# A change to a kernel

A Trainium2 kernel in raw Bass. Each change is traced through the code before it is run; then its result is given, and at the end why.

## The inputs

The reference program's inputs, by name, type and shape:

~~~text
L0_attn_x: float32 [8, 512, 128]
L0_attn_w_qkv: float32 [384, 128]
L0_attn_w_proj: float32 [128, 128]
L0_attn_b_proj: float32 [128]
L0_ffn_gamma: float32 [128]
L0_ffn_beta: float32 [128]
L0_ffn_Wg: float32 [8, 128]
L0_ffn_W1: float32 [8, 128, 512]
L0_ffn_b1: float32 [8, 512]
L0_ffn_W2: float32 [8, 512, 128]
L0_ffn_b2: float32 [8, 128]
L0_c: float32 [8, 128]
L0_wmod: float32 [128, 768]
L1_attn_Wq: float32 [128, 128]
L1_attn_bq: float32 [128]
L1_attn_Wk: float32 [128, 128]
L1_attn_bk: float32 [128]
L1_attn_Wv: float32 [128, 1024]
L1_attn_bv: float32 [1024]
L1_attn_gamma: float32 [128]
L1_attn_beta: float32 [128]
L1_ffn_gate_w: float32 [8, 128]
L1_ffn_expert_w: float32 [8, 128, 128]
L1_c: float32 [8, 128]
L1_wmod: float32 [128, 768]
~~~

## The kernel

This version passes the check below. Parts that the changes do not touch are left out, as marked.

~~~python
import concourse.bass as bass
from concourse import mybir
from contextlib import ExitStack
f32 = mybir.dt.float32
bf16 = mybir.dt.bfloat16
i32 = mybir.dt.int32
ALU = mybir.AluOpType
ACT = mybir.ActivationFunctionType
AX = mybir.AxisListType
P = 128
B, S, D = 8, 512, 128
PAIRS = B // 2
NT = 2 * S // P
QL = S // NT
NC = S // P
EPS = 1e-5
E = 8
F = 512
FC = F // P
H0, DH0 = 16, 8
H1, DH1 = 8, 16
# ... lines 22 to 24 left out
HEADS, GROUPS = B * H1, 2 * B
TILES = 2 * NT + E - 1
# ... lines 27 to 33 stand in the diff
    return range(4 * g, min(4 * g + 4, TILES))
def plan():
    ops, last = {}, {}
    def op(eng, kind, i, j, length, *after, take=None, give=None):
        key = eng, kind, i, j
        deps = [a if len(a) == 2 else (a, 0.0) for a in after if a]
        if (eng, kind) in last:
            deps.append((last[eng, kind], 0.0))
        last[eng, kind] = key
        ops[key] = (length, deps, take, give)
        return key
    def of(eng, kind, i=0, j=0, lag=0.0):
        return ((eng, kind, i, j), lag)
    def ring(ok, eng, kind, i=0, j=0, lag=0.0):
        return of(eng, kind, i, j, lag) if ok else None
    PE, ACT, DVE, POOL, SP = "PE", "ACT", "DVE", "POOL", "SP"
    START = {PE: 7.0, ACT: 7.0, DVE: 9.0, POOL: 9.0, SP: 20.0}
# ... lines 51 to 58 stand in the diff
            op(ACT, "pm", l, k, 1.1, of(PE, "pm", l, k), give=("pm", l, k))
    op(DVE, "ps", 0, 0, 2.7, of(ACT, "pm", 0, 1))
    op(DVE, "ps", 1, 0, 2.0, of(ACT, "pm", 0, 1), ring(True, DVE, "apr"))
# ... lines 62 to 70 stand in the diff
    def own_norm(kind, i, *after):
        op(DVE, kind, i, 0, 2.6, *after)
        op(POOL, kind, i, 0, 1.8, of(DVE, kind, i, lag=.1))
    for i in range(PAIRS):
        own_norm("an1", i, ring(i, DVE, "an2", i - 1))
        op(DVE, "an2", i, 0, 2.2, of(POOL, "an1", i, lag=.1), ring(i, PE, "aot", i - 1), ring(i, DVE, "apr", i - 1))
# ... lines 77 to 83 stand in the diff
            op(PE, "akv", i, j, 1.0, of(ACT, "atr", i), take="pair")
            op(ACT, "akv", i, j, 1.8, of(PE, "akv", i, j), of(DVE, "aph", i), ring(i, PE, "akx", i - 1), give=("akv", i, j))
# ... lines 86 to 115 left out
        for T in range(TILES):
# ... lines 117 to 122 left out
                   ring(q > 1, PE, "bh", (q - 2) // TG, tiles_of((q - 2) % TG)[-1]), take="one")
                op(ACT, "bxt", i, g, .8, of(PE, "bxt", i, g),
                   ring(q > 1, PE, "bh", (q - 2) // TG, tiles_of((q - 2) % TG)[-1]), give=("bxt", i, g))
# ... lines 126 to 140 left out
    for p in range(PAIRS):
# ... lines 142 to 146 left out
        op(PE, "ctr", p, 0, 1.1, of(DVE, "cn4", p), take="pair")
        op(ACT, "ctr", p, 0, 1.5, of(PE, "ctr", p), ring(p, PE, "cpv", 2 * p - 1), ring(p, PE, "cpq", 2 * p - 1), ring(not p, PE, "apr", PAIRS - 1),
# ... lines 149 to 155 stand in the diff
            op(PE, "cpv", b, 0, 1.0, of(ACT, "ctr", p), take="pair")
# ... lines 157 to 163 stand in the diff
            for h in range(H1):
                n, gr = H1 * b + h, 2 * b + h // 4
# ... lines 166 to 182 left out
        for k in range(2):
            op(PE, "fin", p, k, 1.1, of(ACT, "pvo", 4 * p + 3), take="pair")
            op(DVE, "fin", p, k, 1.35, of(PE, "fin", p, k), ring(p, POOL, "fin", p - 1), of(DVE, "bcb", PAIRS - 1),
               give=("fin", p, k))
# ... lines 187 to 194 stand in the diff
        op(PE, "dtr", i, 0, 1.1, of(DVE, "dn2", i), take="pair")
        op(ACT, "dtr", i, 0, 2.0, of(PE, "dtr", i), ring(i > 1, PE, "dx", i - 2, NT - 1), ring(i > 1, PE, "dlg", i - 2), give=("dtr", i, 0))
# ... lines 197 to 206 left out
def arrange(ops, start):
# ... lines 208 to 210 left out
        for d, lag in deps:
# ... lines 212 to 226 left out
    vacant, count, use = {"pair": [0.0] * 2, "one": [0.0] * 3}, {"pair": [0] * 2, "one": [0] * 3}, {}
# ... lines 228 to 230 left out
    for _ in ops:
# ... lines 232 to 240 left out
        length, _, take, give = ops[k]
# ... lines 242 to 251 left out
        for u, lag in users[k]:
# ... lines 253 to 258 left out
        self.eng, self.sem, self.n = eng, sem, 0
    def count(self, ins):
        ins.then_inc(self.sem, 1)
        self.n += 1
# ... lines 263 to 267 left out
def build(nc, io, out):
    ctx = ExitStack()
    with ctx:
        ctx.enter_context(nc.allow_non_contiguous_dma(reason="small weights, laid out by columns once"))
        def sb(name, shape, dt=f32):
            return ctx.enter_context(nc.sbuf_tensor(name, shape, dt))
        def sem(name):
            return ctx.enter_context(nc.semaphore(name))
# ... lines 276 to 278 left out
        X = sb("X", [P, PAIRS * NT, D])
        modb = sb("modb", [P, 2, PAIRS, 4, D])
        identf = sb("identf", [P, P])
        identb = sb("identb", [P, P], bf16)
        mhalf = sb("mhalf", [P, NT])
        scales = sb("scales", [P, NT, 2])
# ... lines 285 to 299 stand in the diff
        dm2 = sb("dm2", [P, 1])
# ... lines 301 to 304 left out
        wa = sb("wa", [P, NT, D])
        xTa = sb("xTa", [P, NT * P])
        bufa = sb("bufa", [P, 6144])
        hb2 = sb("hb2", [P, 2, NT, D])
# ... lines 309 to 323 left out
        class Area:
            def __init__(self, base, size):
                self.base, self.size, self.o = base, size, 0
            def take(self, *shape):
                n = 1
                for k in shape:
                    n *= k
                x = self.base[:, self.o:self.o + n]
                self.o += n
                assert self.o <= self.size, (self.o, self.size)
                if len(shape) == 1:
# ... lines 335 to 341 stand in the diff
        hr = aa.take(2, NC, D)
# ... lines 343 to 354 left out
        ab = Area(bufb[:, :], BUFB)
        hs = ab.take(HR, FC, P)
        xq = ab.take(2, 4 * P)
        ys = ab.take(2, 4, D)
        xg = ab.take(3, 4, D)
# ... lines 360 to 367 stand in the diff
            gw[k] = ab.take(NT, E)
# ... lines 369 to 372 left out
        sq, pm = ab.take(E, E), ab.take(NT, E)
# ... lines 374 to 380 left out
        before, thr = ab.take(E, E), ab.take(24)
        b2_blocks, gates, gatesT = ab.take(NT, D), ab.take(NT, E), ab.take(P)
        ad = Area(bufb[:, :], BUFB)
        exp_raw = ad.take(E, D)
        expT = ad.take(E, D)
        zd = ad.take(NT, D)
        xTd = [ad.take(NT * P) for _ in range(2)]
# ... lines 388 to 394 left out
        stf = stk[:, :, :, :].rearrange("p k h n -> p (k h n)").bitcast(f32)
        cwide = stf[:, 0:1024].rearrange("p (l b q) -> p l b q", l=2, b=B)
# ... lines 397 to 425 stand in the diff
            sem("b_" + n) for n in ("z", "tr", "logits", "exp", "mask", "ranks",
                                    "tile_experts", "slots", "slots_turned", "hidden", "y", "combined", "gates", "gates_turned",
                                    "second_bias", "scattered"))
# ... lines 429 to 444 stand in the diff
            return modb[:, blk, pair, at, :].unsqueeze(1).broadcast_to([P, NT, D])
        def tiles(buf, pair):
            return buf[:, pair * NT:pair * NT + NT, :]
# ... lines 448 to 450 left out
        def psum(kind, i=0, j=0):
            cls, n, _ = USE[kind, i, j]
            return bank(2 * n, 2) if cls == "pair" else bank(4 + n)
        def freed(kind, i=0, j=0):
            cls, n, _ = USE[kind, i, j]
            return free[cls][n]
        def granted(pe, kind, i=0, j=0):
# ... lines 458 to 460 left out
        def emptied(eng, kind, i=0, j=0):
            cls, n, k = USE[kind, i, j]
            eng.wait_ge(free[cls][n], k + 1)
        def tokens4(ps, j):
# ... lines 465 to 502 stand in the diff
                    eng.wait_ge(b_et, i + 1)
# ... lines 504 to 511 stand in the diff
                    if j == 0:
# ... lines 513 to 528 left out
                        .then_inc(ys_out[q % 2], 16)
# ... lines 530 to 539 stand in the diff
                if kind == "cto":
# ... lines 541 to 545 left out
                if kind == "cst":
# ... lines 547 to 551 left out
                    for lo, js in ((0, 3), (3, 2), (5, 1)):
                        eng.dma_start(qst[i % 2][DH1 * lo:DH1 * (lo + js), :, :], rows(0, 0, js)).then_inc(s_in[i % 2], 16)
                    for at, k in enumerate((0, 0, 0, 1, 1, 2)):
                        eng.dma_start(kst[i % 2][DH1 * at:DH1 * at + DH1, :, :], rows(1, k, k + 1))\
# ... lines 556 to 562 stand in the diff
                        eng.dma_start(out[2 * i + bb].rearrange("(h q) d -> q h d", q=QL),
                                      X[QL * bb:QL * (bb + 1), NT * i:NT * (i + 1), :]).then_inc(d_out, 16)
            eng.wait_ge(d_out, 16 * B)
        @block.gpsimd
        def _(p):
# ... lines 568 to 607 left out
            for kind, i, j in ORDER["POOL"]:
# ... lines 609 to 623 left out
                if kind == "pk":
                    own.link(nc.gpsimd.memset(kpat, 0.0))
                    for k in range(2):
                        own.link(nc.gpsimd.affine_select(out=kpat, in_=kpat, compare_op=ALU.not_equal, fill=-1.0, base=-4 * k,
# ... lines 628 to 640 stand in the diff
                    p.wait_ge(a_z, i + 1)
# ... lines 642 to 644 left out
                if kind == "bsc":
                    if j == 0:
                        p.wait_ge(b_pos, i + 1)
                        p.wait_ge(b_z, i + 1)
                        if i == 0:
                            p.wait_ge(zx, 32)
# ... lines 651 to 679 left out
                if kind == "fin":
# ... lines 681 to 683 left out
                    tt(tiles(X, i), tiles(X, i), Fb[:, :, :], ALU.add).then_inc(c_x, 1)
                if kind == "dx":
                    n = NT * i + j
                    emptied(p, "dx", i, j)
                    if i:
                        p.wait_ge(d_x, i)
                    y = prod[:, n % 3]
                    own.link(tt(y[:, 0:4], y[:, 0:4], y[:, 4:8], ALU.add))
                    own.link(tt(y[:, 0:2], y[:, 0:2], y[:, 2:4], ALU.add))
# ... lines 693 to 717 stand in the diff
                    a.wait_ge(a_tr, i + 1)
                    if i:
                        a.wait_ge(a_pr, i)
                    for t in range(2):
                        for bb in range(2):
                            last = nc.scalar.activation(x4a[:, bb, 4 * t:4 * t + 4, :], tokens4(ps, t)[:, bb], ACT.Identity,
                                                        bias=colm[:, 0, 0, 2 * i + bb:2 * i + bb + 1],
                                                        scale=colm[:, 0, 1, 2 * i + bb:2 * i + bb + 1])
                    last.then_inc(freed(*it), 1)
                if kind == "aq":
# ... lines 728 to 730 left out
                    for bb in range(2):
                        a.wait_ge(a_q, 2 * i + bb + 1)
                        nc.scalar.activation(hq_e[:, bb, :], ps[:, S * bb:S * bb + S], ACT.Exp)
                        last = nc.scalar.activation(hr[:, bb].rearrange("p c d -> p (c d)"), ps[:, S * bb:S * bb + S], ACT.Relu)
                    last.then_inc(freed(*it), 1)
                if kind == "akv":
# ... lines 737 to 743 left out
                    nc.scalar.activation(hr[:, j], kv[:, :, 0:D], ACT.Relu).then_inc(freed(*it), 1)
                if kind == "aot":
                    a.wait_ge(a_oT, i + 1)
                    for bb in range(2):
                        last = nc.scalar.copy(oaT.rearrange("p (t b q) -> p b t q", b=2, t=NT)[:, bb],
                                              ps[:, 512 * bb:512 * bb + 512].rearrange("p (t q) -> p t q", t=NT))
# ... lines 750 to 762 stand in the diff
                    nc.scalar.activation(gw["p"], gw["l"], ACT.Exp).then_inc(b_ex, 1)
                if kind == "bgt":
# ... lines 765 to 767 left out
                    nc.scalar.copy(gatesT[0:NT * E, :], ps[0:NT * E, 0:P]).then_inc(freed(*it), 1)
                if kind == "bxt":
                    q, n = TG * i + j, P * len(tiles_of(j))
# ... lines 771 to 778 stand in the diff
                    if n >= HR:
# ... lines 780 to 786 stand in the diff
                    a.wait_ge(b_y, TILES * i + tiles_of(j)[-1] + 1)
                    if q >= 2:
                        a.wait_ge(ys_out[q % 2], 16 * (q // 2))
                    nc.scalar.copy(ys[:, q % 2, 0:m, :], psum("by", i, 4 * j)[:, 0:m * D].rearrange("p (t d) -> p t d", d=D))\
                        .then_inc(freed("by", i, 4 * j), 1)
                if kind == "ctr":
                    a.wait_ge(c_tr, i + 1)
                    if i == 0:
                        a.wait_ge(a_pr, PAIRS)
                    if i:
                        a.wait_ge(c_v, 2 * i)
                        a.wait_ge(c_qk, 4 * i)
# ... lines 799 to 809 stand in the diff
                        a.wait_ge(c_qk, 2 * i + t + 1)
                        nc.scalar.activation(terms[:, t, 0, :], ps[:, 512 * t:512 * t + 512], ACT.Identity,
                                             bias=bqk[:, t:t + 1]).then_inc(c_t1, 1)
                if kind == "mt":
# ... lines 814 to 817 left out
                    nc.scalar.copy(mT[:, i % 2, :], ps.bitcast(bf16)[0:12, 0:S]).then_inc(freed(*it), 1)
# ... lines 819 to 823 left out
                    a.dma_start(qst[b % 2][KS:KM, 4 * h:4 * h + 4, :],
                                mT[:, i % 2, :].unsqueeze(1).broadcast_to([12, 4, S])).then_inc(m_in[i % 2], 16)
                if kind == "ex":
                    if i == 0 and j == 0:
                        a.wait_ge(a_x, PAIRS)
# ... lines 829 to 838 left out
                if kind == "dtr":
# ... lines 840 to 844 left out
                    for t in range(2):
                        for bb in range(2):
                            last = nc.scalar.activation(x4[:, bb, 4 * t:4 * t + 4, :], tokens4(ps, t)[:, bb], ACT.Identity,
                                                        bias=colm[:, 1, 0, 2 * i + bb:2 * i + bb + 1],
                                                        scale=colm[:, 1, 1, 2 * i + bb:2 * i + bb + 1])
                    last.then_inc(freed(*it), 1)
        @block.vector
        def _(v):
# ... lines 853 to 919 left out
            for kind, i, j in ORDER["DVE"]:
                it = kind, i, j
                if it in USE and kind != "bgt":
                    ps = psum(*it)
                if kind == "pc":
                    v.wait_ge(s_mod_c, 1)
                    c4 = ps[:, 0:4 * B].rearrange("p (l j b) -> p l j b", l=2, j=2)
                    own.count(nc.vector.tensor_copy(colm[:, :, 0, :], c4[:, :, 0, :]))
                    nc.vector.tensor_scalar(colm[:, :, 1, :], c4[:, :, 1, :], 1.0, None, ALU.add).then_inc(freed(*it), 1)
                    emptied(v, "pc")
                    nc.vector.tensor_copy(dm2[:, :], half[:, 0:1]).then_inc(s_col, 1)
                if kind == "ps":
# ... lines 932 to 936 left out
                    nc.vector.tensor_copy(dm2[:, :], half[:, 0:1]).then_inc(s_pt, 1)
                if kind == "pvw":
                    v.wait_ge(ld["v"], 32)
                    own.count(nc.vector.tensor_reduce(wqkv1[:, 2, :], wv_raw, axis=AX.X, op=ALU.add))
                    nc.vector.tensor_reduce(bv1[:, :], bv_raw, axis=AX.X, op=ALU.add).then_inc(s_pv, 1)
                if kind == "an1":
                    v.wait_ge(ldx[i], 32)
                    own_stats(kind, i, tiles(X, i))
                if kind == "an2":
                    if i:
                        v.wait_ge(a_oT, i)
                    normalise("an1", i, tiles(X, i), za, a_z)
# ... lines 949 to 970 left out
                if kind == "anm":
# ... lines 972 to 980 left out
                    last.then_inc(freed(*it), 1)
                if kind == "apr":
                    xt = tiles(X, i)
                    v.wait_ge(s_pt, 1)
                    v.wait_ge(a_pr, i + 1)
                    tt(za, ps.rearrange("p (t d) -> p t d", t=NT), modrow(0, i, 2), ALU.mult).then_inc(freed(*it), 1)
# ... lines 987 to 989 left out
                if kind == "bn1":
                    v.wait_ge(a_x, i + 1)
                    own_stats(kind, i, tiles(X, i))
# ... lines 993 to 998 stand in the diff
                    own.link(tt(h, h, modrow(0, i, 4), ALU.mult))
# ... lines 1000 to 1006 left out
                if kind == "blm":
# ... lines 1008 to 1014 left out
                    tt(g["l"], lg, over_experts(g["m"]), ALU.subtract).then_inc(freed("blg", i), 1)
# ... lines 1016 to 1126 left out
                if kind == "fin":
                    if i:
                        v.wait_ge(c_x, i)
                    if i == 0:
                        v.wait_ge(b_cb, PAIRS)
# ... lines 1132 to 1134 left out
                    for hh in range(4):
                        last = tt(Fb[:, 4 * j + hh, :].rearrange("p (r k) -> p r k", r=8), t[:, :, hh, 0:DH1],
# ... lines 1137 to 1145 stand in the diff
                if kind == "dn2":
                    if i:
                        v.wait_ge(d_tr, i)
                    normalise("dn1", i, tiles(X, i), zd, d_z)
                if kind == "dlg":
                    v.wait_ge(d_lg, i + 1)
                    lg = ps[:, 0:NT * E].rearrange("p (t e) -> p t e", t=NT)
                    own.link(nc.vector.tensor_reduce(md, lg, axis=AX.X, op=ALU.max))
                    tt(wd_, lg, over_experts(md), ALU.is_ge).then_inc(freed(*it), 1)
# ... lines 1155 to 1158 left out
                if kind == "dx":
                    n = NT * i + j
                    v.wait_ge(d_mm, n + 1)
                    if n >= 3:
                        v.wait_ge(d_sum, n - 2)
                    tt(prod[:, n % 3], ps.rearrange("p (e d) -> p e d", e=E),
                       ohd[i % 2][:, j, :].unsqueeze(2).broadcast_to([P, E, D]), ALU.mult).then_inc(freed(*it), 1)
                if kind == "ds":
                    xt = tiles(X, i)
                    v.wait_ge(d_sum, NT * (i + 1))
                    own.link(tt(accd, accd, modrow(1, i, 5), ALU.mult))
                    tt(xt, xt, accd, ALU.add).then_inc(d_x, 1)
        @block.tensor
        def _(pe):
            pe.wait_ge(consts, 1)
            for kind, i, j in ORDER["PE"]:
                it = kind, i, j
# ... lines 1176 to 1178 left out
                if kind == "pc":
                    pe.wait_ge(ld["mod"], 32)
                    pe.wait_ge(s_wx, 1)
                    for l, js in enumerate(((0, 1), (3, 4))):
                        for k, m in enumerate(js):
# ... lines 1184 to 1194 stand in the diff
                        o = ps[:, 512 * (r % 2):512 * (r % 2) + 512]
                        if i == 0:
                            last = nc.tensor.matmul(o, lhs, wmod[:, 0, 2 * D:6 * D], start=True, stop=True)
                        else:
# ... lines 1199 to 1207 stand in the diff
                        last = nc.tensor.transpose(ps[:, P * t:P * t + P], za[:, t, :], identf[:, :])
# ... lines 1209 to 1215 stand in the diff
                            .then_inc(a_q, 1)
                if kind == "akv":
# ... lines 1218 to 1222 left out
                if kind == "akx":
                    for bb in range(2):
                        pe.wait_ge(a_pk, 2 * i + bb + 1)
# ... lines 1226 to 1249 left out
                if kind == "btr":
                    pe.wait_ge(b_z, i + 1)
                    for t in range(NT):
# ... lines 1253 to 1262 stand in the diff
                    if i == 0:
# ... lines 1264 to 1272 left out
                if kind == "bgt":
                    pe.wait_ge(b_gt, i + 1)
                    nc.tensor.transpose(ps[0:NT * E, 0:P], gates.rearrange("p t e -> p (t e)"), identf[:, :]).then_inc(b_gT, 1)
                if kind == "bgb":
                    if i == 0:
                        pe.wait_ge(ld["b2"], 16 * NT)
# ... lines 1279 to 1284 left out
                if kind == "bxt":
                    q = TG * i + j
                    pe.wait_ge(x_in[q % 3], 16 * (q // 3 + 1))
                    for t in range(len(tiles_of(j))):
                        last = nc.tensor.transpose(ps[:, P * t:P * t + P], xg[:, q % 3, t, :], identf[:, :])
                    last.then_inc(b_xt, 1)
# ... lines 1291 to 1308 stand in the diff
                    pe.wait_ge(c_z, i + 1)
                    for t in range(NT):
                        last = nc.tensor.transpose(ps[:, P * t:P * t + P], Hb[:, t, :], identf[:, :])
                    last.then_inc(c_tr, 1)
# ... lines 1313 to 1318 stand in the diff
                        nc.tensor.matmul(ps[:, S * t:S * t + S], wqkv1[:, t, :], xTcb, start=True, stop=True).then_inc(c_qk, 1)
# ... lines 1320 to 1357 left out
                if kind == "fin":
                    pe.wait_ge(c_ot, 4 * (i + 1))
                    for r in range(8):
# ... lines 1361 to 1371 stand in the diff
                        last = nc.tensor.transpose(ps[:, P * t:P * t + P], zd[:, t, :], identf[:, :])
                    last.then_inc(d_tr, 1)
# ... lines 1374 to 1395 stand in the diff
    from concourse import mybir as _mybir
# ... lines 1397 to 1404 stand in the diff
    build(nc, io, out)
    r = _run(nc, [arrays], core_ids=[0])
    return r.results[0]["out_0_dram"]
~~~

## The check

Each version is built for the chip and then run in the instruction-level simulator with its race detector on. The run must end, and the outputs must be finite and agree with the reference within bounds. A version can fail by a data race, a semaphore race, a deadlock, NaN or inf, wrong values, a read of memory that it has not written, or a refusal by the build. The simulator fills memory that was never written with NaN and refuses most reads of bytes that still belong to an earlier tile.

## Change 1, to the kernel above

~~~diff
--- before.py
+++ after.py
@@ -27,7 +27,8 @@
 TG = (TILES + 3) // 4
 HR = 6
 WR = 5
-W1ROW, W2ROW = F + FC, FC * D
+W2AT = F + FC
+ROW = W2AT + FC * D
 PR = 2
 BUFB = 17920
 def tiles_of(g):
@@ -51,8 +52,6 @@
     op(SP, "ldv", 0, 0, 15.0)
     op(PE, "pc", 0, 0, 1.9, take="pair")
     op(DVE, "pc", 0, 0, .5, of(PE, "pc"), give=("pc", 0, 0))
-    op(PE, "pw", 0, 0, 1.1, take="pair")
-    op(ACT, "pw", 0, 0, .6, of(PE, "pw"), give=("pw", 0, 0))
     for l in range(2):
         for k in range(2):
             op(PE, "pm", l, k, 3.4, of(DVE, "pc"), ring(l, DVE, "apr"), take="pair")
@@ -62,9 +61,6 @@
     op(DVE, "ps", 2, 0, 4.3, of(ACT, "pm", 1, 1), ring(True, DVE, "apr", 1))
     op(DVE, "pvw", 0, 0, 2.4, of(SP, "ldv", lag=10.0), ring(True, DVE, "apr", 1))
     op(POOL, "pk", 0, 0, 8.0, ring(True, POOL, "anx"))
-    op(POOL, "pb", 0, 0, 2.0, ring(True, POOL, "anx"))
-    op(PE, "pb", 0, 0, .6, of(POOL, "pb"), take="pair")
-    op(ACT, "pb", 0, 0, .3, of(PE, "pb"), give=("pb", 0, 0))
     def norm(kind, i, *after):
         op(DVE, kind, i, 0, 1.7, *after)
         op(POOL, kind, i, 0, 3.5, of(DVE, kind, i))
@@ -77,7 +73,7 @@
         op(POOL, "anx", i, 0, 3.0, of(DVE, "an2", i), of(DVE, "ps", 0), ring(i, POOL, "anx", i - 1))
         op(PE, "atr", i, 0, 1.1, of(DVE, "an2", i), take="pair")
         op(ACT, "atr", i, 0, 2.0, of(PE, "atr", i), of(DVE, "pc"), ring(i, PE, "apr", i - 1), give=("atr", i, 0))
-        op(PE, "aq", i, 0, 1.8, of(ACT, "atr", i), of(ACT, "pw"), take="pair")
+        op(PE, "aq", i, 0, 1.8, of(ACT, "atr", i), take="pair")
         op(ACT, "aq", i, 0, 2.4, of(PE, "aq", i), ring(i, PE, "anm", i - 1, 1), ring(i, DVE, "apk", i - 1, 1), give=("aq", i, 0))
         op(DVE, "aph", i, 0, 1.35, of(ACT, "aq", i))
         for j in range(2):
@@ -149,7 +145,7 @@
            give=("ctr", p, 0))
         for b in (2 * p, 2 * p + 1):
             op(PE, "cpq", b, 0, 1.8, of(ACT, "ctr", p), ring(not b, DVE, "pvw"), take="pair")
-            op(ACT, "cpq", b, 0, 1.4, of(PE, "cpq", b), of(ACT, "pb"), ring(b, SP, "cto", b - 1, lag=4.5))
+            op(ACT, "cpq", b, 0, 1.4, of(PE, "cpq", b), ring(b, SP, "cto", b - 1, lag=4.5))
             op(DVE, "cpq", b, 0, 1.5, of(ACT, "cpq", b), ring(b, POOL, "cpt", b - 1), ring(not b, SP, "ckp", lag=4.0),
                give=("cpq", b, 0))
             op(POOL, "cpt", b, 0, 3.3, of(DVE, "cpq", b), ring(b, SP, "cto", b - 1, lag=4.5))
@@ -157,7 +153,7 @@
             op(DVE, "cpv", b, 0, .8, of(PE, "cpv", b), ring(b > 2, PE, "pv", 2 * b - 5, NC - 1), ring(b == 2, DVE, "blm", PAIRS - 1),
                give=("cpv", b, 0))
             if not b:
-                op(SP, "ckp", 0, 0, 1.0, of(DVE, "bcb", 0), of(DVE, "pvw"), of(ACT, "pb"), of(DVE, "ps", 2), of(POOL, "pk"))
+                op(SP, "ckp", 0, 0, 1.0, of(DVE, "bcb", 0), of(DVE, "pvw"), of(DVE, "ps", 2), of(POOL, "pk"))
             op(SP, "cto", b, 0, .6, of(POOL, "cpt", b), ring(b, SP, "cst", b - 1, lag=8.0))
             op(SP, "cst", b, 0, 4.0, of(SP, "cto", b, lag=4.5), ring(b > 1, PE, "s2", 4 * (2 * b - 3) + NC - 1, 3),
                ring(not b, SP, "ckp"))
@@ -187,8 +183,7 @@
         op(POOL, "fin", p, 0, 4.9, of(DVE, "fin", p, 1))
         if p == 0:
             op(SP, "dl", 0, 0, .6, of(DVE, "bcb", PAIRS - 1))
-            op(PE, "dw", 0, 0, 1.1, of(SP, "dl", lag=6.0), take="pair")
-            op(DVE, "dw", 0, 0, 1.3, of(PE, "dw"), give=("dw", 0, 0))
+            op(DVE, "dw", 0, 0, 1.3, of(SP, "dl", lag=6.0))
         i = p
         norm("dn1", i, of(POOL, "fin", i), ring(i, DVE, "dn2", i - 1))
         op(DVE, "dn2", i, 0, 2.2, of(POOL, "dn1", i), ring(i, PE, "dtr", i - 1))
@@ -285,15 +280,10 @@
         half = sb("half", [P, NT])
         epst = sb("epst", [P, NT])
         prio = sb("prio", [P, E])
-        wgT = sb("wgT", [P, E])
-        gateT = sb("gateT", [P, E])
         colm = sb("colm", [P, 2, 2, B])
-        gam0 = sb("gam0", [P, 1])
-        bet0 = sb("bet0", [P, 1])
-        gam1 = sb("gam1", [P, 1])
-        bet1 = sb("bet1", [P, 1])
-        bqk_raw = sb("bqk_raw", [P, 2])
-        bqk = sb("bqk", [P, 2])
+        cols = sb("cols", [P, 2 * E + 6])
+        wgT, gateT, bqk = cols[:, 0:E], cols[:, E:2 * E], cols[:, 2 * E + 4:2 * E + 6]
+        gam0, bet0, gam1, bet1 = (cols[:, 2 * E + k:2 * E + k + 1] for k in range(4))
         wqkv1 = sb("wqkv1", [P, 3, D])
         bv1 = sb("bv1", [P, D])
         rd1 = sb("rd1", [P, 2, 8, 4])
@@ -335,7 +325,7 @@
                     return x
                 names = "abcdef"[:len(shape)]
                 return x.rearrange("p (%s) -> p %s" % (" ".join(names), " ".join(names)), **dict(zip(names, shape)))
-        wqkv_raw, wproj_raw, wqkvT, wprojT = wa[:, 0:3, :], wa[:, 3, :], wa[:, 4:7, :], wa[:, 7, :]
+        wqkvT, wprojT = wa[:, 4:7, :], wa[:, 7, :]
         aa = Area(bufa[:, :], 6144)
         k_e = aa.take(2, NC, D)
         hq_e = aa.take(2, S)
@@ -360,8 +350,7 @@
         yt = ab.take(2, NT, D)
         z2 = ab.take(NT, D)
         xTl = vv[:, 2].rearrange("p c h d -> p (c h d)")
-        w1s = ab.take(WR, W1ROW)
-        w2s = ab.take(WR, W2ROW)
+        ws = ab.take(WR, ROW)
         gw = {}
         at = ab.o
         for k in ("l", "p", "p2", "w", "oh1", "oh2"):
@@ -397,29 +386,25 @@
         wmod = stf[:, 1024:1024 + 1536].rearrange("p (l n) -> p l n", l=2)
         wv_raw = stf[:, 3072:4096].rearrange("p (o j) -> p o j", j=8)
         bv_raw = stf[:, 4096:5120].rearrange("p (o j) -> p o j", j=8)
-        wqk_raw = stf[:, 5120:5376].rearrange("p (t d) -> p t d", t=2)
-        identp = stf[:, 5376:5504]
-        zero = stf[:, 5504:5632]
-        cT, cs = (stf[:, 5632 + 16 * k:5648 + 16 * k].rearrange("p (l b) -> p l b", l=2) for k in range(2))
+        cT, cs = (stf[:, 5120 + 16 * k:5136 + 16 * k].rearrange("p (l b) -> p l b", l=2) for k in range(2))
+        zero = hb2[:, :, :, :].rearrange("p k t d -> p (k t d)")[:, 0:TILES * D // 2]
         hb = [stf[:, 6144:6144 + NT * D].rearrange("p (t d) -> p t d", t=NT), hb2[:, 0], hb2[:, 1], wa[:, :, :]]
         kpat = rest[0:12, :, :].rearrange("p t n -> p (t n)").bitcast(bf16).rearrange("p (h n) -> p h n", h=4)
         scr = yt[:, :, :, :].rearrange("p k t d -> p (k t d)")
         def dram(name, shape, dt=f32):
             return nc.dram_tensor(name, shape, dt, kind="Internal").ap()
-        w1d, w2d = dram("first_weights", [E, P, W1ROW]), dram("second_weights", [E, P, W2ROW])
         xs = [dram(f"slots_in{k}", [TILES * P, D]) for k in range(2)]
         yd = [dram(f"slots_out{k}", [TILES * P, D]) for k in range(2)]
         split = dram("split", [2, 3, P, S], bf16)
         own_v, own_p = sem("own_v"), sem("own_p")
-        ld = {k: sem("ld_" + k) for k in ("c", "mod", "w0", "wg", "w1", "v", "bc", "wd", "e", "b2")}
+        ld = {k: sem("ld_" + k) for k in ("c", "mod", "w0", "cols", "w1", "v", "bc", "e", "b2")}
         ldx = [sem(f"ld_x{k}") for k in range(PAIRS)]
         consts, s_kp, zx = sem("consts"), sem("pattern_made"), sem("slots_zeroed")
         stats_ready = {k: sem("stats_ready_" + k) for k in NORMS}
         rstd_ready = {k: sem("rstd_ready_" + k) for k in NORMS}
         free = {"pair": [sem(f"banks{k}_free") for k in range(2)], "one": [sem(f"bank{k}_free") for k in range(3)]}
-        (s_silu, s_wx, s_wT, s_mod, s_col, s_mod_c, s_pt, s_pv, s_wq, s_bq) = (
-            sem(n) for n in ("silu_exp", "c_wide", "weights_turned", "mod_in_psum", "mod_cols", "mod_cols_in_psum", "mod_done",
-                             "v_weights", "wq_in_place", "bias_turned"))
+        s_silu, s_wx, s_mod, s_col, s_mod_c, s_pt, s_pv = (
+            sem(n) for n in ("silu_exp", "c_wide", "mod_in_psum", "mod_cols", "mod_cols_in_psum", "mod_done", "v_weights"))
         (a_z, a_tr, a_q, a_pq, a_kv, a_pk, a_kvx, a_num, a_oT, a_pr, a_xb, a_x) = (
             sem("a_" + n) for n in ("z", "tr", "q", "phi_q", "kv", "phi_k", "kvx", "num", "oT", "proj", "biased", "x"))
         (b_z, b_tr, b_lg, b_ex, b_mask, b_rank, b_et, b_pos, b_xt, b_mm, b_y, b_cb, b_gt, b_gT, b_gb, sc_out) = (
@@ -429,16 +414,15 @@
         ga_in = [sem(f"b_gathered{k}") for k in range(4)]
         ys_out = [sem(f"b_y_stored{k}") for k in range(2)]
         x_in = [sem(f"b_slots_in{k}") for k in range(3)]
-        w1_in = [sem(f"b_first_weights_in{k}") for k in range(WR)]
-        w2_in = [sem(f"b_second_weights_in{k}") for k in range(WR)]
+        w_in = [sem(f"b_weights_in{k}") for k in range(WR)]
         (c_n2, c_h, c_z, c_tr, c_qk, c_v, c_t1, c_T, c_s1, c_mx, c_mt, c_s2x, c_pv, c_ot, c_fT, c_x, k_in) = (
             sem("c_" + n) for n in ("first_norm", "modulated", "z", "tr", "qk", "v", "term1", "terms", "scores",
                                     "maxsplit", "maxT", "scoresT", "pv", "out", "outT", "x", "pattern_in"))
         t_out = sem("c_terms_out")
         s_in = [sem(f"c_stacks_in{k}") for k in range(2)]
         m_in = [sem(f"c_max_in{k}") for k in range(2)]
-        d_z, d_wT, d_tr, d_lg, d_mm, d_sum, d_x, d_out = (
-            sem("d_" + n) for n in ("z", "weights_turned", "tr", "logits", "expert", "summed", "x", "out"))
+        d_z, d_w, d_tr, d_lg, d_mm, d_sum, d_x, d_out = (
+            sem("d_" + n) for n in ("z", "weights_made", "tr", "logits", "expert", "summed", "x", "out"))
         block = ctx.enter_context(nc.Block())
         def modrow(blk, pair, j):
             at = {(0, 2): 0, (0, 3): 1, (0, 4): 2, (0, 5): 3, (1, 0): 0, (1, 1): 1, (1, 2): 2, (1, 5): 3}[blk, j]
@@ -465,38 +449,23 @@
             return ps[:, 512 * j:512 * j + 512].rearrange("p (t b q) -> p b t q", t=4, b=2)
         @block.sync
         def _(eng):
-            for l, k in enumerate(("L0_c", "L1_c")):
-                eng.dma_start(cT[:, l, :], io[k].rearrange("b d -> d b")).then_inc(ld["c"], 16)
             def load_x(pair):
-                for bb in range(2):
-                    eng.dma_start(X[QL * bb:QL * (bb + 1), NT * pair:NT * (pair + 1), :],
-                                  io["L0_attn_x"][2 * pair + bb].rearrange("(h q) d -> q h d", q=QL)).then_inc(ldx[pair], 16)
+                eng.dma_start(tiles(X, pair), io["x"][pair]).then_inc(ldx[pair], 16)
             load_x(0)
             for l, k in enumerate(("L0_wmod", "L1_wmod")):
                 eng.dma_start(wmod[:, l, :], io[k]).then_inc(ld["mod"], 16)
+            eng.dma_start(cols[:, :], io["cols"]).then_inc(ld["cols"], 16)
             for pair in range(1, PAIRS):
                 load_x(pair)
-            eng.dma_start(wgT[:, :], io["L0_ffn_Wg"].rearrange("e d -> d e")).then_inc(ld["wg"], 16)
-            for t, k in ((gam0, "L0_ffn_gamma"), (bet0, "L0_ffn_beta"), (gam1, "L1_attn_gamma"), (bet1, "L1_attn_beta")):
-                eng.dma_start(t[:, :], io[k].unsqueeze(1)).then_inc(ld["wg"], 16)
-            eng.dma_start(w1d[:, :, 0:F], io["L0_ffn_W1"]).then_inc(ld["wd"], 16)
-            for c in range(FC):
-                eng.dma_start(w2d[:, :, D * c:D * c + D], io["L0_ffn_W2"][:, P * c:P * c + P, :]).then_inc(ld["wd"], 16)
-                eng.dma_start(w1d[:, :, F + c:F + c + 1], io["L0_ffn_b1"][:, P * c:P * c + P].unsqueeze(2))\
-                   .then_inc(ld["wd"], 16)
             eng.wait_ge(consts, 2)
+            for k in range(2):
+                eng.dma_start(xs[k].rearrange("(p t) d -> p (t d)", p=P).rearrange("p (h n) -> p h n", h=2),
+                              zero.unsqueeze(1).broadcast_to([P, 2, TILES * D // 2])).then_inc(zx, 16)
+            eng.dma_start(stf[:, 4096:5120], io["L1_attn_bv"].unsqueeze(0).broadcast_to([P, 8 * D])).then_inc(ld["v"], 16)
+            eng.dma_start(stf[:, 3072:4096], io["L1_attn_Wv"]).then_inc(ld["v"], 16)
+            eng.dma_start(wqkv1[:, 0:2, :], io["qk"]).then_inc(ld["w1"], 16)
             for t in range(NT):
                 eng.dma_start(b2_blocks[E * t:E * t + E, t, :], io["L0_ffn_b2"]).then_inc(ld["b2"], 16)
-            for k in range(2):
-                eng.dma_start(xs[k].rearrange("(t p) d -> p t d", p=P),
-                              zero.unsqueeze(1).broadcast_to([P, TILES, D])).then_inc(zx, 16)
-            eng.dma_start(gateT[:, :], io["L1_ffn_gate_w"].rearrange("e d -> d e")).then_inc(ld["wg"], 16)
-            for t, k in enumerate("qk"):
-                eng.dma_start(wqk_raw[:, t, :], io["L1_attn_W" + k]).then_inc(ld["w1"], 16)
-                eng.dma_start(bqk_raw[:, t:t + 1], io["L1_attn_b" + k].unsqueeze(1)).then_inc(ld["w1"], 16)
-            eng.dma_start(stf[:, 4096:5120], io["L1_attn_bv"].unsqueeze(0).broadcast_to([P, 8 * D])).then_inc(ld["v"], 16)
-            eng.dma_start(stf[:, 3072:4096], io["L1_attn_Wv"]).then_inc(ld["v"], 16)
-            eng.wait_ge(ld["wd"], 16 * (1 + 2 * FC))
             def tile_weights(n):
                 i, T = divmod(n, TILES)
                 if T == 0:
@@ -504,8 +473,7 @@
                 if n >= WR:
                     eng.wait_ge(b_y, n - WR + 1)
                 e = eng.value_load(et[i][0:1, T:T + 1], min_val=0, max_val=E - 1)
-                eng.dma_start(w1s[:, n % WR, :], w1d[bass.ds(e, 1)].rearrange("e p n -> p (e n)")).then_inc(w1_in[n % WR], 16)
-                eng.dma_start(w2s[:, n % WR, :], w2d[bass.ds(e, 1)].rearrange("e p n -> p (e n)")).then_inc(w2_in[n % WR], 16)
+                eng.dma_start(ws[:, n % WR, :], io["experts"][bass.ds(e, 1)].rearrange("e p n -> p (e n)")).then_inc(w_in[n % WR], 16)
             for kind, i, j in ORDER["SP"]:
                 if kind == "bxl":
                     q = TG * i + j
@@ -530,10 +498,8 @@
                 if kind == "ckp":
                     eng.wait_ge(b_cb, 1)
                     eng.wait_ge(s_pv, 1)
-                    eng.wait_ge(s_bq, 1)
                     eng.wait_ge(s_pt, 3)
                     eng.wait_ge(s_kp, 1)
-                    eng.wait_ge(zx, 32)
                     for k in range(2):
                         for g in range(2):
                             eng.dma_start(kst[k][KS:KM, 4 * g:4 * g + 4, :], kpat).then_inc(k_in, 16)
@@ -556,7 +522,7 @@
                             .then_inc(s_in[i % 2], 16)
                 if kind == "dl":
                     eng.wait_ge(b_cb, PAIRS)
-                    eng.dma_start(exp_raw, io["L1_ffn_expert_w"].rearrange("e f h -> f e h")).then_inc(ld["e"], 16)
+                    eng.dma_start(exp_raw, io["last_experts"]).then_inc(ld["e"], 16)
                 if kind == "dst":
                     eng.wait_ge(d_x, i + 1)
                     for bb in range(2):
@@ -628,13 +594,6 @@
                                                          pattern=[[-1, 4], [0, S]], channel_multiplier=1))
                     nc.gpsimd.affine_select(out=kpat, in_=kpat, compare_op=ALU.not_equal, fill=-1.0, base=-8,
                                             pattern=[[-1, 4], [0, S]], channel_multiplier=1).then_inc(s_kp, 1)
-                if kind == "pb":
-                    p.wait_ge(ld["w1"], 64)
-                    for t in range(2):
-                        own.count(nc.gpsimd.tensor_copy(wqkv1[:, t, :].rearrange("p (i h) -> p h i", h=H1),
-                                                        wqk_raw[:, t, :].rearrange("p (h i) -> p h i", h=H1)))
-                    nc.gpsimd.tensor_copy(identp.rearrange("p (i h) -> p h i", h=H1),
-                                          identf[:, :].rearrange("p (h i) -> p h i", h=H1)).then_inc(s_wq, 1)
                 if kind == "anx":
                     p.wait_ge(s_pt, 1)
                     p.wait_ge(ld["bc"], 16)
@@ -693,25 +652,19 @@
                     tt(accd[:, j, :], y[:, 0], y[:, 1], ALU.add).then_inc(d_sum, 1)
         @block.scalar
         def _(a):
-            a.dma_start(wqkv_raw, io["L0_attn_w_qkv"].rearrange("(t p) d -> p t d", p=P)).then_inc(ld["w0"], 16)
-            a.dma_start(wproj_raw, io["L0_attn_w_proj"]).then_inc(ld["w0"], 16)
-            a.wait_ge(ld["c"], 32)
+            a.dma_start(cT, io["c"]).then_inc(ld["c"], 16)
+            a.dma_start(wa[:, 4:8, :], io["qkv_proj"]).then_inc(ld["w0"], 16)
+            a.wait_ge(ld["c"], 16)
             nc.scalar.activation(cs[:, :, :], cT[:, :, :], ACT.Exp, scale=-1.0).then_inc(s_silu, 1)
             a.dma_start(bproj, io["L0_attn_b_proj"].unsqueeze(0).broadcast_to([P, D])).then_inc(ld["bc"], 16)
             for kind, i, j in ORDER["ACT"]:
                 it = kind, i, j
-                if kind in ("pw", "pm", "pb", "atr", "aq", "akv", "aot", "btr", "ctr", "cpq", "mt", "dtr", "bxt", "bh", "bgt"):
+                if kind in ("pm", "atr", "aq", "akv", "aot", "btr", "ctr", "cpq", "mt", "dtr", "bxt", "bh", "bgt"):
                     ps = psum(*it)
-                if kind == "pw":
-                    a.wait_ge(s_wT, 1)
-                    nc.scalar.copy(wa[:, 4:8, :].rearrange("p t d -> p (t d)"), ps[:, 0:4 * D]).then_inc(freed(*it), 1)
                 if kind == "pm":
                     a.wait_ge(s_mod, 2 * i + j + 1)
                     nc.scalar.copy(modb[:, i, 2 * j:2 * j + 2].rearrange("p r j d -> p r (j d)"),
                                    ps.rearrange("p (r n) -> p r n", r=2)).then_inc(freed(*it), 1)
-                if kind == "pb":
-                    a.wait_ge(s_bq, 1)
-                    nc.scalar.copy(bqk[:, :], ps[:, 0:2]).then_inc(freed(*it), 1)
                 if kind == "atr":
                     if i == 0:
                         a.wait_ge(s_col, 1)
@@ -750,13 +703,13 @@
                     last.then_inc(freed(*it), 1)
                 if kind == "btr":
                     if i == 0:
-                        a.wait_ge(ld["wg"], 96)
+                        a.wait_ge(ld["cols"], 16)
                     if i:
                         a.wait_ge(b_lg, i)
                     a.wait_ge(b_tr, i + 1)
                     for t in range(2):
                         last = nc.scalar.activation(xTl[:, 512 * t:512 * t + 512], ps[:, 512 * t:512 * t + 512], ACT.Identity,
-                                                    bias=bet0[:, :], scale=gam0[:, :])
+                                                    bias=bet0, scale=gam0)
                     last.then_inc(freed(*it), 1)
                 if kind == "blg":
                     emptied(a, "blg", i)
@@ -771,8 +724,8 @@
                     a.wait_ge(b_xt, q + 1)
                     if q >= 2:
                         a.wait_ge(b_mm, TILES * ((q - 2) // TG) + min(4 * ((q - 2) % TG) + 4, TILES))
-                    nc.scalar.activation(xq[:, q % 2, 0:n], ps[:, 0:n], ACT.Identity, bias=bet0[:, :],
-                                         scale=gam0[:, :]).then_inc(freed(*it), 1)
+                    nc.scalar.activation(xq[:, q % 2, 0:n], ps[:, 0:n], ACT.Identity, bias=bet0,
+                                         scale=gam0).then_inc(freed(*it), 1)
                 if kind == "bh":
                     n = TILES * i + j
                     a.wait_ge(b_mm, n + 1)
@@ -780,7 +733,7 @@
                         a.wait_ge(b_y, n - HR + 1)
                     for fc in range(FC):
                         last = nc.scalar.activation(hs[:, n % HR, fc, :], ps[:, P * fc:P * fc + P],
-                                                    ACT.Gelu_apprx_tanh, bias=w1s[:, n % WR, F + fc:F + fc + 1])
+                                                    ACT.Gelu_apprx_tanh, bias=ws[:, n % WR, F + fc:F + fc + 1])
                     last.then_inc(freed(*it), 1)
                 if kind == "by":
                     q, m = TG * i + j, len(tiles_of(j))
@@ -799,11 +752,9 @@
                     x4 = xTc[:, :].rearrange("p (b t q) -> p b t q", b=2, t=NT)
                     for t in range(2):
                         last = nc.scalar.activation(x4[:, :, 4 * t:4 * t + 4, :], tokens4(ps, t), ACT.Identity,
-                                                    bias=bet1[:, :], scale=gam1[:, :])
+                                                    bias=bet1, scale=gam1)
                     last.then_inc(freed(*it), 1)
                 if kind == "cpq":
-                    if i == 0:
-                        emptied(a, "pb")
                     if i:
                         a.wait_ge(t_out, 16 * i)
                     for t in range(2):
@@ -993,6 +944,8 @@
                 if kind == "bn2":
                     if i == PAIRS - 1:
                         v.wait_ge(a_pr, PAIRS)
+                    if i == 1:
+                        v.wait_ge(zx, 32)
                     h = hb[i]
                     normalise("bn1", i, tiles(X, i), h, None)
                     v.wait_ge(s_pt, 1)
@@ -1137,9 +1090,8 @@
                                   rd1[:, j, :, hh].unsqueeze(2).broadcast_to([P, 8, DH1]), ALU.mult)
                     last.then_inc(freed(*it), 1)
                 if kind == "dw":
-                    v.wait_ge(d_wT, 1)
-                    tt(expT, ps.rearrange("p (e d) -> p e d", e=E), identf[:, :].unsqueeze(1).broadcast_to([P, E, D]),
-                       ALU.add).then_inc(freed(*it), 1)
+                    v.wait_ge(ld["e"], 16)
+                    tt(expT, exp_raw, identf[:, :].unsqueeze(1).broadcast_to([P, E, D]), ALU.add).then_inc(d_w, 1)
                 if kind == "dn1":
                     v.wait_ge(c_x, i + 1)
                     stats(kind, i, tiles(X, i))
@@ -1184,11 +1136,6 @@
                             last = nc.tensor.matmul(ps[:, 16 * l + 8 * k:16 * l + 8 * k + 8], wmod[:, l, D * m:D * m + D],
                                                     cs[:, l, :], start=True, stop=True)
                     last.then_inc(s_mod_c, 1)
-                if kind == "pw":
-                    pe.wait_ge(ld["w0"], 32)
-                    for t in range(4):
-                        last = nc.tensor.transpose(ps[:, D * t:D * t + D], wa[:, t, :], identf[:, :])
-                    last.then_inc(s_wT, 1)
                 if kind == "pm":
                     for r in (2 * j, 2 * j + 1):
                         lhs = cwide[:, i, 2 * r:2 * r + 2, :].rearrange("p b q -> p (b q)")
@@ -1199,9 +1146,6 @@
                             nc.tensor.matmul(o[:, 0:3 * D], lhs, wmod[:, 1, 0:3 * D], start=True, stop=True)
                             last = nc.tensor.matmul(o[:, 3 * D:4 * D], lhs, wmod[:, 1, 5 * D:6 * D], start=True, stop=True)
                     last.then_inc(s_mod, 1)
-                if kind == "pb":
-                    pe.wait_ge(s_wq, 1)
-                    nc.tensor.matmul(ps[:, 0:2], identp, bqk_raw[:, :], start=True, stop=True).then_inc(s_bq, 1)
                 if kind == "atr":
                     pe.wait_ge(a_z, i + 1)
                     for t in range(NT):
@@ -1209,7 +1153,7 @@
                     last.then_inc(a_tr, 1)
                 if kind == "aq":
                     if i == 0:
-                        emptied(pe, "pw")
+                        pe.wait_ge(ld["w0"], 16)
                     emptied(pe, "atr", i)
                     for bb in range(2):
                         nc.tensor.matmul(ps[:, S * bb:S * bb + S], wqkvT[:, 0, :], xTab[:, bb, :], start=True, stop=True)\
@@ -1253,10 +1197,10 @@
                         last = nc.tensor.transpose(ps[:, P * t:P * t + P], z2[:, t, :], identf[:, :])
                     last.then_inc(b_tr, 1)
                 if kind == "blg":
-                    pe.wait_ge(ld["wg"], 96)
+                    pe.wait_ge(ld["cols"], 16)
                     emptied(pe, "btr", i)
                     for t in range(NT):
-                        last = nc.tensor.matmul(ps[:, E * t:E * t + E], xTl[:, P * t:P * t + P], wgT[:, :],
+                        last = nc.tensor.matmul(ps[:, E * t:E * t + E], xTl[:, P * t:P * t + P], wgT,
                                                 start=True, stop=True)
                     last.then_inc(b_lg, 1)
                 if kind == "brk":
@@ -1291,18 +1235,17 @@
                 if kind == "bh":
                     q, n, x = TG * i + j // 4, TILES * i + j, j % 4
                     emptied(pe, "bxt", i, j // 4)
-                    pe.wait_ge(w1_in[n % WR], 16 * (n // WR + 1))
+                    pe.wait_ge(w_in[n % WR], 16 * (n // WR + 1))
                     for fc in range(FC):
-                        last = nc.tensor.matmul(ps[:, P * fc:P * fc + P], w1s[:, n % WR, P * fc:P * fc + P],
+                        last = nc.tensor.matmul(ps[:, P * fc:P * fc + P], ws[:, n % WR, P * fc:P * fc + P],
                                                 xq[:, q % 2, P * x:P * x + P], start=True, stop=True)
                     last.then_inc(b_mm, 1)
                 if kind == "by":
                     n, x = TILES * i + j, j % 4
                     y = psum("by", i, j - x)[:, P * x:P * x + P]
                     emptied(pe, "bh", i, j)
-                    pe.wait_ge(w2_in[n % WR], 16 * (n // WR + 1))
                     for fc in range(FC):
-                        last = nc.tensor.matmul(y, hs[:, n % HR, fc, :], w2s[:, n % WR, D * fc:D * fc + D],
+                        last = nc.tensor.matmul(y, hs[:, n % HR, fc, :], ws[:, n % WR, W2AT + D * fc:W2AT + D * fc + D],
                                                 start=(fc == 0), stop=(fc == FC - 1))
                     last.then_inc(b_y, 1)
                 if kind == "ctr":
@@ -1313,6 +1256,7 @@
                 if kind in ("cpq", "cpv"):
                     xTcb = xTc[:, :].rearrange("p (b n) -> p b n", b=2)[:, i % 2, :]
                     pe.wait_ge(s_pv, 1)
+                    pe.wait_ge(ld["w1"], 16)
                     emptied(pe, "ctr", i // 2)
                 if kind == "cpq":
                     for t in range(2):
@@ -1361,11 +1305,6 @@
                         last = nc.tensor.transpose(ps[:, P * r:P * r + P], OT[:, j, r].rearrange("p b q -> p (b q)"),
                                                    identf[:, :])
                     last.then_inc(c_fT, 1)
-                if kind == "dw":
-                    pe.wait_ge(ld["e"], 16)
-                    for e in range(E):
-                        last = nc.tensor.transpose(ps[:, D * e:D * e + D], exp_raw[:, e, :], identf[:, :])
-                    last.then_inc(d_wT, 1)
                 if kind == "dtr":
                     pe.wait_ge(d_z, i + 1)
                     for t in range(NT):
@@ -1374,22 +1313,36 @@
                 if kind == "dlg":
                     emptied(pe, "dtr", i)
                     for t in range(NT):
-                        last = nc.tensor.matmul(ps[:, E * t:E * t + E], xTd[i % 2][:, P * t:P * t + P], gateT[:, :],
+                        last = nc.tensor.matmul(ps[:, E * t:E * t + E], xTd[i % 2][:, P * t:P * t + P], gateT,
                                                 start=True, stop=True)
                     last.then_inc(d_lg, 1)
                 if kind == "dx":
                     emptied(pe, "dtr", i)
                     if i == 0 and j == 0:
-                        emptied(pe, "dw")
+                        pe.wait_ge(d_w, 1)
                     for e2 in range(2):
                         last = nc.tensor.matmul(ps[:, 512 * e2:512 * e2 + 512], xTd[i % 2][:, P * j:P * j + P],
                                                 expT[:, 4 * e2:4 * e2 + 4, :].rearrange("p e d -> p (e d)"),
                                                 start=True, stop=True)
                     last.then_inc(d_mm, 1)
-_INS = ['L0_attn_x', 'L0_attn_w_qkv', 'L0_attn_w_proj', 'L0_attn_b_proj', 'L0_ffn_gamma', 'L0_ffn_beta', 'L0_ffn_Wg',
-        'L0_ffn_W1', 'L0_ffn_b1', 'L0_ffn_W2', 'L0_ffn_b2', 'L0_c', 'L0_wmod', 'L1_attn_Wq', 'L1_attn_bq', 'L1_attn_Wk',
-        'L1_attn_bk', 'L1_attn_Wv', 'L1_attn_bv', 'L1_attn_gamma', 'L1_attn_beta', 'L1_ffn_gate_w', 'L1_ffn_expert_w',
-        'L1_c', 'L1_wmod']
+_ASIS = ["L0_attn_b_proj", "L0_ffn_b2", "L0_wmod", "L1_attn_bv", "L1_attn_Wv", "L1_wmod"]
+def laid_out(np, a):
+    def per_head(w):
+        return w.reshape(w.shape[:-1] + (H1, DH1)).swapaxes(-1, -2).reshape(w.shape)
+    r = {k: a[k] for k in _ASIS}
+    r["x"] = a["L0_attn_x"].reshape(PAIRS, 2, NT, QL, D).transpose(0, 1, 3, 2, 4).reshape(PAIRS, P, NT, D)
+    r["c"] = np.stack([a["L0_c"].T, a["L1_c"].T], 1)
+    r["qkv_proj"] = np.concatenate([a["L0_attn_w_qkv"].reshape(3, D, D), a["L0_attn_w_proj"][None]]).transpose(2, 0, 1)
+    r["qk"] = np.stack([per_head(a["L1_attn_Wq"]), per_head(a["L1_attn_Wk"])], 1)
+    r["cols"] = np.concatenate(
+        [a["L0_ffn_Wg"].T, a["L1_ffn_gate_w"].T]
+        + [a[k][:, None] for k in ("L0_ffn_gamma", "L0_ffn_beta", "L1_attn_gamma", "L1_attn_beta")]
+        + [per_head(a[k])[:, None] for k in ("L1_attn_bq", "L1_attn_bk")], 1)
+    r["experts"] = np.concatenate(
+        [a["L0_ffn_W1"], a["L0_ffn_b1"].reshape(E, FC, P).transpose(0, 2, 1),
+         a["L0_ffn_W2"].reshape(E, FC, P, D).transpose(0, 2, 1, 3).reshape(E, P, FC * D)], 2)
+    r["last_experts"] = a["L1_ffn_expert_w"].transpose(2, 0, 1)
+    return r
 def kernel(**inputs):
     import numpy as _np
     import concourse.bacc as _bacc
@@ -1397,8 +1350,8 @@
     from concourse.bass_utils import run_bass_kernel_spmd as _run
     nc = _bacc.Bacc("TRN2", target_bir_lowering=False, num_devices=1)
     arrays, io = {}, {}
-    for name in _INS:
-        a = _np.ascontiguousarray(inputs[name])
+    for name, a in laid_out(_np, inputs).items():
+        a = _np.ascontiguousarray(a)
         arrays[f"in_{name}_dram"] = a
         io[name] = nc.dram_tensor(f"in_{name}_dram", a.shape, _mybir.dt.from_np(a.dtype), kind="ExternalInput").ap()
     out = nc.dram_tensor("out_0_dram", (B, S, D), _mybir.dt.float32, kind="ExternalOutput").ap()
~~~

### Trace

1. The diff, hunk by hunk.
- Constants: `W1ROW, W2ROW` become `W2AT`, `ROW`.
- Plan: `pw` (PE, ACT), `pb` (POOL, PE, ACT) and PE `dw` go; `aq`, `cpq`, `ckp` lose those dependencies; DVE `dw` hangs on SP `dl`.
- Buffers: `cols` [P, 22] replaces `wgT`, `gateT`, four columns and `bqk`; raw views of `wa` go; `ws` merges `w1s`, `w2s`; `cT`, `cs` move to stf 5120; `zero` moves into `hb2`; DRAM scratch `w1d`, `w2d` goes.
- Semaphores: `ld["wg"]`, `ld["wd"]` go, `ld["cols"]` comes; `s_wT`, `s_wq`, `s_bq` go; `w_in` replaces two lists; `d_w` replaces `d_wT`.
- SP queue: `load_x` becomes one DMA; `cols`, `qk`, zero stores, expert loads and `last_experts` change.
- POOL: `pb` body goes.
- ACT: one `cT` load, one `wa[:, 4:8, :]` load, `pw`/`pb` bodies go, waits on `ld["cols"]`, bias from `ws`.
- DVE: `zx` wait in `bn2`, new `dw` body.
- PE: `pw`, `pb`, `dw` go; waits on `ld["w0"]`, `ld["w1"]`, `w_in`, `d_w`.
- Host: `laid_out` prepares the inputs.

2. Expert rows. F = 512, FC = 4, so `W2AT` = 516 and `ROW` = 516 + 512 = 1028. Before, 5 * 516 + 5 * 512 = 5140 floats; now 5 * 1028 = 5140, the same. The host concatenates W1 (512), b1 (4), W2 (512) along the last axis: 1028. W2 at (e, p, c, d) matches `W2AT + D * fc`. Tile n = 0 uses slot 0 and waits for 16; n = 5 uses slot 0 again and waits for 32; n = 91, the last, uses slot 1 and waits 16 * 19 = 304, and slot 1 is used by n = 1, 6, ..., 91, which is 19 loads. The reload waits `b_y >= n - 4`, so `by` of n - 5 has finished, and that also follows its `bh` through `emptied(pe, "bh", i, j)`. Is `by` short of a weight wait? The `bh` matmul of the same n on PE waited for the whole row, and `by` waits for that tile's ACT evacuation. Closed.

3. Zero stores. TILES = 23, so `zero` has 23 * 128 / 2 = 1472 columns of the 2048 in `hb2`. The destination row is 2944 = 2 * 1472 floats per partition, and 128 * 23 rows are covered. The writer of `zero` is in lines left out; SP waits `consts` for 2 before reading, as it did. The DMA still reads `hb2` when `hb[1]` might be written: `bn2` with i = 1 now waits `zx` 32, both stores. `hb[2]` is written by i = 2, later on the same DVE list. The Trainium skill's page "DMA: Bandwidth & Descriptors" says only the full completion count means that the data has landed; two increments of 16 make exactly 32. POOL `bsc` keeps its own wait on 32. Removing the `zx` wait from `ckp` matters only where `zero` lies in `stk`, and it no longer does.

4. `cT` and `cs` occupy stf 5120 to 5151. `bv_raw` ends at 5120 and `hb[0]` begins at 6144: no overlap. One load of [D, 2, B] raises `ld["c"]` to 16 and ACT waits for 16.

5. Attention weights. One DMA on the ACT queue fills `wa[:, 4:8, :]` and raises `ld["w0"]` to 16; PE `aq` at i = 0 waits for 16. Host layout: (t, p, d) transposed by (2, 0, 1) is (d, t, p), which is what four PE transposes gave. `wprojT` is read later on PE. `wa` is overwritten as `hb[3]` only after `a_pr` reaches PAIRS. Closed.

6. `cols`. Widths: 8 + 8 + 4 + 2 = 22 = 2E + 6, in the order of the views. ACT waits `ld["cols"]` 16 at `btr`, PE at `blg`. ACT reads `bet1`, `gam1`, `bqk` later, in `ctr` and `cpq`. The permutation of the q/k weights and of the biases is the same `per_head`, matching the old `p (i h)` writing from `p (h i)`.

7. `wqkv1[:, 0:2, :]` is loaded by one DMA and PE waits `ld["w1"]` 16 before `cpq` and `cpv`. The slice written by DVE `pvw` is separate and covered by `s_pv`.

8. Last experts. `exp_raw` is loaded after `b_cb` reaches 4. DVE waits `ld["e"]` 16, adds the identity and raises `d_w`; PE waits `d_w` 1 before the first `dx`. `expT` overlays floats 1024 to 2047, part of `hs`; `b_cb` = 4 follows the gathered outputs and so the last `by`, as far as the printed waits show. (h, e, f) equals the former transposed layout.

9. Input x. The host reshapes [8, 512, 128] to (4, 2, 8, 64, 128), then to (4, 128, 8, 128), matching `tiles(X, pair)`. Shapes agree. Now the counts. The old loader ran `for bb in range(2)` with `.then_inc(ldx[pair], 16)`, giving 32 per pair. The new one is
`eng.dma_start(tiles(X, pair), io["x"][pair]).then_inc(ldx[pair], 16)`
once per pair: `load_x(0)` and then pairs 1 to 3. Each `ldx` ends at 16.

10. Who waits on `ldx`? DVE `an1` has
`v.wait_ge(ldx[i], 32)`
and no hunk touches that line. At i = 0 it asks for 32 from a semaphore that stops at 16. Could the DMA give more? `then_inc(..., 16)` adds 16 in all: the Trainium skill's DMA page has its engines, with any excess from the sequencer, add up to 16. Could another instruction add the rest? The old loader's two DMAs supplied exactly the 32, one semaphore per pair, and no printed line raises `ldx` elsewhere. The suspicion is not closed.

11. Following it: DVE stops at the first `an1`, so `an2` never runs and `a_z` stays 0. PE `atr` cannot pass `pe.wait_ge(a_z, i + 1)`, and ACT `atr` stops on `a_tr`. SP eventually waits on `b_et` or another value DVE work must produce, and `d_out` never reaches 128. No printed path around the wait exists.

12. Does anything fail earlier? The merged tiles shrink storage, the new DMAs keep matching shapes, and the removed PE/ACT pairs lose matching `take` and `give` entries together. The early DMAs write disjoint regions, among them `wa` 4:8, X, stf, `cols`. No race or refusal is seen before `an1`.

13. Weighing. The layout changes, `zero` overlay and merged weight ring hold in the printed lines. The one fault is the stale count of 32 against an increment of 16, certain on every schedule and for every pair, met first at pair 0. The expected result is that the Vector queue waits for ever and the run ends as a deadlock.

Verdict before the run: it deadlocks (chance of passing: 2 in 100).

### Result

The version deadlocked.

~~~text
DeadlockException: Deadlock detected!
simulate(): machine quiescent with 28 timeline(s) still parked — deadlock:
  core 0 I-1739: parked on SemWait { wait: SyncWait { sync_type: semaphore, id: 118, ant_name: Some("stats_ready_an1"), wait_mode: sem_ge_imm, wait_value: Some(1), wait_reg: None }, receive_overhead_ns: 35 }
  core 0 I-2678: parked on SemWait { wait: SyncWait { sync_type: semaphore, id: 137, ant_name: Some("mod_in_psum"), wait_mode: sem_ge_imm, wait_value: Some(2), wait_reg: None }, receive_overhead_ns: 8 }
  core 0 I-4324: parked on SemWait { wait: SyncWait { sync_type: semaphore, id: 111, ant_name: Some("ld_x0"), wait_mode: sem_ge_imm, wait_value: Some(32), wait_reg: None }, receive_overhead_ns: 7 }
[cut]
~~~

## Trying a fix

Step 10 found this fault. In the message, I-4324 is parked on `ld_x0` at 32, the wait of `an1` at pair 0. The repair asks for the 16 that one load supplies. The message is cut; no other printed wait names `ldx`.

~~~diff
--- before.py
+++ after.py
@@ -892,5 +892,5 @@
                     nc.vector.tensor_reduce(bv1[:, :], bv_raw, axis=AX.X, op=ALU.add).then_inc(s_pv, 1)
                 if kind == "an1":
-                    v.wait_ge(ldx[i], 32)
+                    v.wait_ge(ldx[i], 16)
                     own_stats(kind, i, tiles(X, i))
                 if kind == "an2":
~~~

Each `ldx[pair]` receives exactly 16 from its single load, so a wait for 16 both passes and means that the whole pair has landed. The other printed counts agree: `ld["c"]`, `ld["w0"]`, `ld["cols"]`, `ld["w1"]` and `w_in`. The risk is a second fault that the early stop hid, in the `zero` overlay on `hb2`, in the earlier loads or in a wait among the lines left out. That leaves a pass likely. Chance of passing: 87 in 100.

The patched version passed the check.

The run confirms that the stale count was what stopped this version, and no second fault showed in the simulator; the patched version was not run on a chip. The patch cures the fault, adds no order and gives up nothing of the change. `load_x` could instead issue two DMAs per pair for the old count, but that would take back the merged load. No run tested the other hunks alone.

## Why change 1 failed

The rule is arithmetic: a wait for at least a count never passes when all increments of that semaphore add up to less. It comes from the code's own counts. Before the change the two DMAs of the loop `for bb in range(2)` supplied the 32 that `an1` waits for. A chip would hang in the same way (not run), since the Trainium skill's "DMA: Bandwidth & Descriptors" page has one DMA with this increment bring its semaphore to 16.

The trace in hindsight. The trace's forecast was right, and by the true cause. Steps 9 and 10 decided it, and they hold.

Step 11 is doubtful in a detail, "ACT `atr` stops on `a_tr`": the printed waiter for the parked `mod_in_psum` >= 2 is ACT `pm` (0, 1), so ACT likely stopped there. Its account of SP waiting on `b_et` or another value is a guess that the printed message does not settle.

Step 12 speaks of "the removed PE/ACT pairs", but `dw` was a PE/DVE pair. Its "The merged tiles shrink storage" does not hold for the weight ring, which step 2 rightly counts as 5140 floats before and after; the small columns merged into `cols` do shrink, from 24 floats to 22.

Step 3 rested on the left-out writer of `zero`. The patched version differs from the failing one by one line, so its run raised no objection to the overlay, the weight ring or the host layouts. That says nothing about the chip.

To carry over. When several DMAs that share a semaphore are merged into one, recount the increments per semaphore and compare them with every wait on it, including waits on other engines that the diff does not touch.
